# A change to a kernel

A Trainium2 kernel in raw Bass. Each change is traced through the code before it is run; then its result is given, and at the end why.

## The inputs

From the reference program:

~~~python
kernel_name = 'mk_dlrm_tower_d1_rec_r8_5eaf27'
~~~

The reference program's inputs, by name, type and shape:

~~~text
r_dense_x: float32 [2048, 128]
ids: int32 [2048, 26]
tbl_0: float32 [125000, 128]
tbl_1: float32 [1000, 128]
tbl_2: float32 [1000, 128]
tbl_3: float32 [12500, 128]
tbl_4: float32 [12500, 128]
tbl_5: float32 [1000, 128]
tbl_6: float32 [1250, 128]
tbl_7: float32 [1000, 128]
tbl_8: float32 [1000, 128]
tbl_9: float32 [1250, 128]
tbl_10: float32 [1000, 128]
tbl_11: float32 [1000, 128]
tbl_12: float32 [12500, 128]
tbl_13: float32 [12500, 128]
tbl_14: float32 [1250, 128]
tbl_15: float32 [1250, 128]
tbl_16: float32 [1000, 128]
tbl_17: float32 [1250, 128]
tbl_18: float32 [12500, 128]
tbl_19: float32 [12500, 128]
tbl_20: float32 [1000, 128]
tbl_21: float32 [1250, 128]
tbl_22: float32 [1250, 128]
tbl_23: float32 [1250, 128]
tbl_24: float32 [1250, 128]
tbl_25: float32 [12500, 128]
W_top1: float32 [479, 512]
b_top1: float32 [512]
W_top2: float32 [512, 256]
b_top2: float32 [256]
W_top3: float32 [256, 1]
~~~

## The kernel

This version passes the check below. Parts that the changes do not touch are left out, as marked.

~~~python
import concourse.bass as bass
from concourse import mybir
from contextlib import ExitStack
def dlrm_tower(nc, dense, ids, tables, w1, b1, w2, b2, w3, out):
    fp32, f32r = mybir.dt.float32, mybir.dt.float32r
    fp16, i32 = mybir.dt.float16, mybir.dt.int32
    ALU = mybir.AluOpType
    ACT = mybir.ActivationFunctionType
    P = 128
    B, D = dense.shape
    NF = len(tables)
    F = NF + 1
    FP = 32
    TILES = B // P
    SUPER = TILES // 2
    SB = 2 * P
    N1, N2 = w1.shape[1], w2.shape[1]
    PAIRS = F * (F - 1) // 2
    ZC = 3
    ZB = 3
    ZN = [F - 1 - i for i in range(0, F - 1, ZB)]
    ZAT = [ZB * sum(ZN[:b]) for b in range(len(ZN))]
    ZK = ZB * sum(ZN) // ZC
    assert ZK * ZC == ZB * sum(ZN) and ZK <= P
    QUADS = P // 4
    LOOKUPS = [[1, 2], [7, 8], [10, 11], [5, 16]]
    ONEHOT = [f for group in LOOKUPS for f in group]
    GROUPS = [[0, 3, 6, 9], [12, 13, 14, 15], [17, 18, 19], [20, 21, 22, 23], [4], [24, 25, NF]]
    SLOTS = [f for group in GROUPS for f in group]
    GATHERED = [f for f in SLOTS if f != NF]
    PARTS = [[0, 1, 2], [3], [4, 5]]
    IN_PART = [sum(f != NF for g in part for f in GROUPS[g]) for part in PARTS]
    DENSE_SLOT = SLOTS.index(NF)
    NG, NO = len(GATHERED), len(ONEHOT)
    ROWS = tables[ONEHOT[0]].shape[0]
    CH = 8
    RP = ROWS // CH
    RS = RP // 16 * 16
    NL = len(LOOKUPS)
    AT = [sum(len(x) for x in LOOKUPS[:g]) for g in range(NL)]
    HOTS = 3
    RING = 3
    assert (SUPER - 2) % RING == 0
    def slot(phase, t):
        return (2 * phase + t) % RING
    def first_tile(phase):
        return 0 if slot(phase, 0) < slot(phase, 1) else 1
    W1Z_RUNS = []
    row = 0
    for i in range(F - 1):
        at, left = ZAT[i // ZB] + i % ZB * ZN[i // ZB], F - 1 - i
        while left:
            n = min(left, ZK - at % ZK)
            W1Z_RUNS.append((at // ZK, at % ZK, row, n))
            at, row, left = at + n, row + n, left - n
    GP = 8
    QG = QUADS // GP
    assert QG * 4 * F <= 512
    assert sorted(ONEHOT + SLOTS) == list(range(F)) and all(tables[f].shape[0] == ROWS for f in ONEHOT)
    ROWT = [[("rows", t, g) for g in range(len(GROUPS))] for t in range(2)]
    PER = 2 * len(GROUPS)
    assert PER % 2 == 0
    def fill_of(s, name):
        n = name[1] if name[0] == "ids" else NL + len(GROUPS) * name[1] + name[2]
        return n % 2, s * (PER // 2) + n // 2 + 1
    ctx = ExitStack()
    with ctx:
        def sb(name, shape, dt):
            return ctx.enter_context(nc.sbuf_tensor(name, shape, dt))
        def pb(name, shape, dt):
            return ctx.enter_context(nc.psum_tensor(name, shape, dt))
        def sem(name):
            return ctx.enter_context(nc.semaphore(name))
# ... lines 74 to 84 left out
        slots_flat = [features[:, i].rearrange("p c f -> p (c f)") for i in range(RING)]
        ids_raw = slots_flat[0][:, 0:TILES * NF].bitcast(i32).rearrange("p (t f) -> p t f", t=TILES)
        ids_half = slots_flat[0][:, TILES * NF:TILES * NF + SB // 2].bitcast(fp16).rearrange("p (t k) -> p t k", t=2)[:, :, 0:SUPER * NO]
        denseT = sb("denseT", [P, RING, SB], fp32)
        gram_sb = sb("gram_sb", [P, 2, F, QUADS], fp32)
        grams, gramsT = gram_sb[:, 0], gram_sb[:, 1]
# ... lines 91 to 93 left out
        h1 = sb("h1", [P, N1 // P, SB], fp32)
        h2 = sb("h2", [P, 2, N2], fp32)
# ... lines 96 to 98 left out
        def place(flat, n):
            return flat[0:RP, n * CH * D:(n + 1) * CH * D].rearrange("p (k d) -> p k d", k=CH)
        rows1 = rows[:, 1].rearrange("p g d -> p (g d)")
        ROWS_PLACES, SLOT_PLACES = 2, P * FP // (CH * D)
# ... lines 103 to 107 left out
        w1z_hi = sb("w1z_hi", [ZK, ZC, N1], f32r)
        w1z_lo = sb("w1z_lo", [ZK, ZC, N1], f32r)
        w1d = sb("w1d", [P, N1], fp32)
        w2_sb = sb("w2_sb", [P, N1 // P, N2], fp32)
        w3_rows = sb("w3_rows", [P, N2], fp32)
        b1_sb = sb("b1_sb", [P, N1 // P], fp32)
        b2_rows = sb("b2_rows", [P, N2], fp32)
        ids_dram = nc.dram_tensor("ids_dram", (SUPER * NO, SB), fp16, kind="Internal").ap()
        fillp = [pb(f"fillp{i}", [P, 512], fp32) for i in range(2)]
        lookp = [pb(f"lookp{i}", [P, 512], fp32) for i in range(2)]
        gramp = [pb(f"gramp{i}", [P, 512], fp32) for i in range(2)]
        mlpp = pb("mlpp", [P, 2, 512], fp32)
        idsp = mlpp[0:SUPER * NO, 0, 0:P].bitcast(fp16)
        zp = [mlpp[0:ZK, 1, 0:ZC * P], gramp[1][0:ZK, 0:ZC * P]]
        ids_loaded = sem("ids_loaded")
        gather_ids_loaded = sem("gather_ids_loaded")
        table_loaded = [sem(f"table_loaded{k}") for k in range(NO)]
        w1z_loaded = sem("w1z_loaded")
        w1z_zeroed = sem("w1z_zeroed")
        weights_loaded = sem("weights_loaded")
        rows_gathered = [[sem(f"rows_gathered{i}_{part}") for part in range(len(PARTS))] for i in range(2)]
# ... lines 129 to 142 left out
        z_filled = sem("z_filled")
        zT_hi_ready = sem("zT_hi_ready")
        zT_lo_ready = sem("zT_lo_ready")
# ... lines 146 to 153 left out
        gram_filled = sem("gram_filled")
        gram_drained = sem("gram_drained")
        gram_turned = sem("gram_turned")
# ... lines 157 to 159 left out
        h2_filled = sem("h2_filled")
        h2_ready = sem("h2_ready")
        ids_stored = sem("ids_stored")
        ids_spread = sem("ids_spread")
        ids_shifted = sem("ids_shifted")
        y_ready = sem("y_ready")
        block = ctx.enter_context(nc.Block())
        def wait_filled(eng, s, name):
            bank, count = fill_of(s, name)
            eng.wait_ge(bank_filled[bank], count)
            return bank
        def wait_drained(eng, s, name):
            bank, count = fill_of(s, name)
            eng.wait_ge(bank_drained[bank], count)
        ID_RUNS = []
        for phase in range(RING):
# ... lines 176 to 180 left out
        def run_of(fs):
            return slice(fs[0], fs[-1] + 1, fs[1] - fs[0] if len(fs) > 1 else 1)
        dense_v = dense.rearrange("(p t) d -> p t d", t=TILES)
        @block.sync
        def _(sp):
            ids_v = ids.rearrange("(p t) f -> p t f", t=TILES)
            sp.dma_start(gather_ids[:, :, :], ids_v).then_inc(gather_ids_loaded, 16)
            for at, tiles in ID_RUNS:
                sp.dma_start(ids_raw[:, at, :], ids_v[:, tiles, :]).then_inc(ids_loaded, 16)
            def load_dense(t, tile):
                sp.dma_start(rows[:, t, DENSE_SLOT, :], dense_v[:, tile, :]).then_inc(dense_loaded[t], 16)
            for k, f in enumerate(ONEHOT):
                rows_v = tables[f].rearrange("(p k) d -> p k d", k=CH)
                sp.dma_start(table_raw[k][0:RS], rows_v[0:RS]).then_inc(table_loaded[k], 16)
                sp.dma_start(table_raw[k][RS:RP], rows_v[RS:RP]).then_inc(table_loaded[k], 16)
                if k < 2:
                    load_dense(k, k)
            sp.dma_start(w1d[:, :], w1[PAIRS:PAIRS + D, :]).then_inc(weights_loaded, 16)
            sp.dma_start(w2_sb[:, :, :], w2.rearrange("(c p) n -> p c n", p=P)).then_inc(weights_loaded, 16)
            sp.dma_start(w3_rows[:, :], bass.AP(w3.tensor, w3.offset, [[0, P], [1, N2]])).then_inc(weights_loaded, 16)
            sp.dma_start(b1_sb[:, :], b1.rearrange("(c p) -> p c", p=P),
                         allow_slow_non_contiguous=True).then_inc(weights_loaded, 16)
            sp.dma_start(b2_rows[:, :], bass.AP(b2.tensor, b2.offset, [[0, P], [1, N2]])).then_inc(weights_loaded, 16)
            sp.wait_ge(ids_ready, 1)
            sp.dma_start(ids_dram, ids_rows[0:SUPER * NO, :]).then_inc(ids_stored, 16)
            sp.wait_ge(ids_stored, 16)
            def spread_ids(u):
                sp.wait_ge(onehot_built, u * NO)
                row = ids_dram[bass.ds(u * NO, NO), :]
                sp.dma_start(ids_all[0:RP].rearrange("p g j c -> p (g j) c"),
                             bass.AP(row.tensor, row.offset, [[0, RP], [SB, NO], [1, SB]])).then_inc(ids_spread, 16)
            spread_ids(1)
            sp.wait_ge(w1z_zeroed, 2)
            for c, at, row, n in W1Z_RUNS:
                sp.dma_start(w1z_raw[c][at:at + n, :], w1[row:row + n, :]).then_inc(w1z_loaded, 16)
            for s in range(1, SUPER):
                for t in range(2):
                    wait_drained(sp, s - 1, ROWT[t][-1])
                    load_dense(t, bass.ds(s * 2 + t, 1))
                    if t == 0 and s < SUPER - 1:
                        spread_ids(s + 1)
            sp.wait_ge(y_ready, SUPER)
            sp.dma_start(out.rearrange("(p t) o -> p (t o)", t=TILES), y[:, :]).then_inc(out_stored, 16)
            sp.wait_ge(out_stored, 16)
        WEIGHTS = 5 * 16
        @block.gpsimd
        def _(pool):
            pool.memset(ids_rows[:, :].bitcast(fp32), 0.0).then_inc(ids_rows_zeroed, 1)
            pool.wait_ge(zeroed, 1)
            pool.affine_select(out=ident[:, :], in_=ident[:, :], compare_op=ALU.not_equal, fill=1.0,
                               base=0, pattern=[[-1, P]], channel_multiplier=1).then_inc(ident_made, 1)
            pool.iota(minus_row[:, :], [[0, 1]], base=0, channel_multiplier=-CH,
                      allow_small_or_imprecise_dtypes=True).then_inc(rows_numbered, 1)
            pool.wait_ge(gather_ids_loaded, 16)
            def gather(t, s):
                pool.sem_inc(gather_begun, 1)
                for part, groups in enumerate(PARTS):
                    for f in [f for g in groups for f in GROUPS[g] if f != NF]:
                        pool.indirect_dma_start(
                            rows[:, t, SLOTS.index(f), :], None, tables[f],
                            bass.IndirectOffsetOnAxis(ap=gather_ids[:, s * 2 + t, f:f + 1], axis=0)).then_inc(rows_gathered[t][part], 16)
            gather(0, 0)
            pool.wait_ge(lo_ready, ROWS_PLACES)
            gather(1, 0)
            for s in range(1, SUPER):
                for t in range(2):
                    wait_drained(pool, s - 1, ROWT[t][-1])
                    gather(t, s)
        @block.tensor
        def _(pe):
            def open_fill(s, name):
                bank, count = fill_of(s, name)
                if not isinstance(count, int) or count > 1:
                    pe.wait_ge(bank_drained[bank], count - 1)
                return bank
            def ids_fill(it, s, g):
                bank = open_fill(it, ("ids", g))
                for j in range(len(LOOKUPS[g])):
                    row = ident16[:, bass.ds(s * NO + AT[g] + j, 1)].to_broadcast([P, P])
                    last = pe.matmul(fillp[bank][:, j * SB:(j + 1) * SB], row, ids_rows[:, :], start=True, stop=True)
                last.then_inc(bank_filled[bank], 1)
            def lookup_part(s, k, n):
                g = max(x for x in range(NL) if AT[x] <= k)
                j = k - AT[g]
                half, c0 = n // 2, n % 2 * (CH // 2)
                first = isinstance(s, int) and s == 0
                if n == 0:
                    pe.wait_ge(onehot_half, s * NO + k + 1)
                    if first:
                        pe.wait_ge(hi_ready, k + 1)
                    if j == 0 and not (first and g < 2):
                        pe.wait_ge(lookup_drained, s * NL + g - 1)
                elif n == 1:
                    pe.wait_ge(onehot_built, s * NO + k + 1)
                elif n == 2 and first:
                    pe.wait_ge(lo_ready, k + 1)
                table = (table_hi, table_lo)[half]
                for c in range(c0, c0 + CH // 2):
                    last = pe.matmul(lookp[g % 2][:, j * SB:(j + 1) * SB], table[:, k, c, :], onehot[:, k % HOTS, c, :],
                                     start=(half == 0 and c == 0), stop=(half == 1 and c == CH - 1))
                if n == 3:
                    last.then_inc(looked_up, 1)
            def lookup(s, g):
                for j in range(len(LOOKUPS[g])):
                    for n in range(4):
                        lookup_part(s, AT[g] + j, n)
            def rows_fill(s, t, g):
                bank = open_fill(s, ("rows", t, g))
                part = [g in groups for groups in PARTS].index(True)
                if g == PARTS[part][0]:
                    pe.wait_ge(rows_gathered[t][part], (s + 1) * (16 * IN_PART[part]))
                if g == len(GROUPS) - 1:
                    pe.wait_ge(dense_loaded[t], (s + 1) * 16)
                slot = sum(len(x) for x in GROUPS[:g])
                for j in range(len(GROUPS[g])):
                    last = pe.transpose(fillp[bank][:, j * D:(j + 1) * D], rows[:, t, slot + j, :], ident[:, :])
                last.then_inc(bank_filled[bank], 1)
            def z_fill(s, t):
                pe.wait_ge(z_packed, s * 2 + t + 1)
                for c in range(ZC):
                    last = pe.transpose(zp[t][:, c * P:(c + 1) * P], z[:, t, c * ZK:(c + 1) * ZK], ident[:, :])
                last.then_inc(z_filled, 1)
            def features_ready(s, t):
                for name in ROWT[t][-2:]:
                    wait_drained(pe, s, name)
                pe.wait_ge(lookup_drained, s * NL + NL)
            def gram(s, phase, t, groups):
                for g in groups:
                    if g >= 2:
                        pe.wait_ge(gram_drained, (s * 2 + t) * GP + g - 1)
                    elif g == 0 and not (isinstance(s, int) and s == 0 and t == 0):
                        pe.wait_ge(gram_drained, (s * 2 + t) * GP)
                    for q in range(QG):
                        at = 4 * (g * QG + q)
                        quad = features[:, slot(phase, t), at:at + 4, :]
                        last = pe.matmul(gramp[g % 2][:, q * 4 * F:(q + 1) * 4 * F],
                                         quad.rearrange("d j f -> d (j f)"), quad[:, :, 0:F], start=True, stop=True)
                    last.then_inc(gram_filled, 1)
            def units(n):
                return mlpp[:, n // 2, n % 2 * SB:(n % 2 + 1) * SB]
            def layer1_dense(phase, half):
                for n in (2 * half, 2 * half + 1):
                    pe.matmul(units(n), w1d[:, n * P:(n + 1) * P], denseT[:, phase, :],
                              start=(n % 2 == 0), stop=False, skip_group_check=True)
            def layer1(n):
                for c in range(ZC):
                    for w, zT in ((w1z_hi, zT_hi), (w1z_hi, zT_lo), (w1z_lo, zT_hi)):
                        last = pe.matmul(units(n), w[:, c, n * P:(n + 1) * P], zT[:, c, :],
                                         start=False, stop=(c == ZC - 1 and w is w1z_lo), skip_group_check=True)
                if n % 2 == 1:
                    last.then_inc(h1_filled, 1)
            def layer2(u, t, half):
                for c in (2 * half, 2 * half + 1):
                    if t == 0 and c % 2 == 0:
                        pe.wait_ge(h1_ready, u * 2 + c // 2 + 1)
                    last = pe.matmul(mlpp[:, 0, t * N2:(t + 1) * N2], h1[:, c, t * P:(t + 1) * P], w2_sb[:, c, :],
                                     start=(c == 0), stop=(c == N1 // P - 1))
                if t == 1 and half == 1:
                    last.then_inc(h2_filled, 1)
            def next_layer1(u):
                pe.wait_ge(h2_ready, u + 1)
            def gram_beside_lookups(s, phase, t):
                parts = [(k, n) for k in range(t * NO // 2, (t + 1) * NO // 2) for n in range(4)]
                gram(s, phase, t, (0,))
                for g in range(1, GP):
                    gram(s, phase, t, (g,))
                    for k, n in parts[2 * (g - 1):2 * g if g < GP - 1 else len(parts)]:
                        lookup_part(s + 1, k, n)
            def superblock(s, phase):
                mlp = not (isinstance(s, int) and s == 0)
                ahead = not (isinstance(s, int) and s == SUPER - 1)
                if mlp:
                    before = (phase - 1) % RING
                    rows_fill(s, 0, 0)
                    rows_fill(s, 0, 1)
                    layer1_dense(before, 0)
                    rows_fill(s, 0, 2)
                    z_fill(s - 1, 1)
                for g in (3, 4, 5):
                    rows_fill(s, 0, g)
                if mlp:
                    pe.wait_ge(zT_lo_ready, s * 2)
                    layer1_dense(before, 1)
                    for n in range(N1 // P):
                        layer1(n)
                features_ready(s, 0)
                if not ahead:
                    gram(s, phase, 0, (0, 1))
                    layer2(s - 1, 0, 0)
                    gram(s, phase, 0, (2, 3))
                    layer2(s - 1, 0, 1)
                    gram(s, phase, 0, (4, 5))
                    layer2(s - 1, 1, 0)
                    gram(s, phase, 0, (6, 7))
                    for g in range(4):
                        rows_fill(s, 1, g)
                    layer2(s - 1, 1, 1)
                    z_fill(s, 0)
                    rows_fill(s, 1, 4)
                    rows_fill(s, 1, 5)
                    next_layer1(s - 1)
                    features_ready(s, 1)
                    gram(s, phase, 1, (0, 1, 2))
                    layer1_dense(phase, 0)
                    gram(s, phase, 1, (3, 4))
                    pe.wait_ge(zT_lo_ready, s * 2 + 1)
                    layer1_dense(phase, 1)
                    gram(s, phase, 1, (5, 6, 7))
                    z_fill(s, 1)
                    pe.wait_ge(zT_lo_ready, s * 2 + 2)
                    for n in range(N1 // P):
                        layer1(n)
                    for t in range(2):
                        for half in range(2):
                            layer2(s, t, half)
                    return
                gram_beside_lookups(s, phase, 0)
                rows_fill(s, 1, 0)
                rows_fill(s, 1, 1)
                if mlp:
                    layer2(s - 1, 0, 0)
                rows_fill(s, 1, 2)
                if mlp:
# ... lines 404 to 430 left out
            pe.wait_ge(pads_zeroed, 2)
            superblock(0, 0)
            pe.wait_ge(pads_zeroed, RING)
            pe.wait_ge(w1z_hi_ready, 1)
            pe.wait_ge(w1z_lo_ready, 1)
            pe.wait_ge(weights_loaded, WEIGHTS)
            with pe.Fori(0, (SUPER - 2) // RING) as i:
                for n in range(1, RING + 1):
                    superblock(i * RING + n, n % RING)
            superblock(SUPER - 1, (SUPER - 1) % RING)
        @block.scalar
        def _(act):
            def copy(o, i):
                return act.activation(o, i, ACT.Copy)
            def drain_rows(s, phase, t, g):
                bank = wait_filled(act, s, ("rows", t, g))
                dst = features[:, slot(phase, t)].rearrange("d (q j) f -> d f j q", j=4)
                src = fillp[bank][:, :].rearrange("d (f j q) -> d f j q", j=4, q=QUADS)
                fs = GROUPS[g]
                def copy_rows(fs):
                    if run_of(fs).step > 1 or len(fs) == 1:
                        return copy(dst[:, run_of(fs)], src[:, 0:len(fs)])
                    return copy(dst.rearrange("d f j q -> d j q f")[:, :, :, run_of(fs)],
                                src[:, 0:len(fs)].rearrange("d f j q -> d j q f"))
                if NF in fs:
                    copy_rows(fs)
                    at = fs.index(NF) * P
                    last = copy(denseT[:, phase, t * P:(t + 1) * P], fillp[bank][:, at:at + P])
                else:
                    last = copy_rows(fs)
                last.then_inc(bank_drained[bank], 1)
            def drain_gram(s, t, g):
                act.wait_ge(gram_filled, s * (2 * GP) + GP * t + g + 1)
                for j in range(4):
                    src = gramp[g % 2][32 * j:32 * j + 32, 0:QG * 4 * F].rearrange("f (q c) -> f c q", q=QG)
                    last = copy(grams[32 * j:32 * j + 32, :, g * QG:(g + 1) * QG], src[:, j * F:(j + 1) * F])
                last.then_inc(gram_drained, 1)
            def drain_ids(it, g):
                bank = wait_filled(act, it, ("ids", g))
                n = len(LOOKUPS[g]) * SB
                act.activation(ids_all[:, g].rearrange("p j c -> p (j c)")[:, 0:n], fillp[bank][:, 0:n], ACT.Identity,
                               bias=minus_row[:, :]).then_inc(bank_drained[bank], 1)
            def drain_lookup(s, phase, g):
                act.wait_ge(looked_up, s * NO + AT[g] + len(LOOKUPS[g]))
                a, b = sorted((slot(phase, 0), slot(phase, 1)))
                dst = features[:, a:b + 1:b - a][:, :, :, run_of(LOOKUPS[g])]
                n = len(LOOKUPS[g])
                copy(dst, lookp[g % 2][:, 0:n * SB].rearrange("d (f t c) -> d t c f", f=n, t=2)).then_inc(lookup_drained, 1)
            def high_z(s, t):
                act.wait_ge(z_filled, s * 2 + t + 1)
                copy(zT_hi[:, :, t * P:(t + 1) * P],
                     zp[t].rearrange("k (c n) -> k c n", c=ZC)).then_inc(zT_hi_ready, 1)
            def relu1(u, half):
                act.wait_ge(h1_filled, u * 2 + half + 1)
                for n in (2 * half, 2 * half + 1):
                    last = act.activation(h1[:, n, :], mlpp[:, half, n % 2 * SB:(n % 2 + 1) * SB],
                                          ACT.Relu, bias=b1_sb[:, n:n + 1])
                last.then_inc(h1_ready, 1)
            def high_w1z():
                act.wait_ge(w1z_loaded, 16 * len(W1Z_RUNS))
                for c in range(ZC):
                    last = copy(w1z_hi[:, c], w1z_raw[c])
                last.then_inc(w1z_hi_ready, 1)
            def drain_grams(s, t, groups):
                if groups[0] == 0 and not (isinstance(s, int) and s == 0 and t == 0):
                    act.wait_ge(gram_turned, s * 2 + t)
                for g in groups:
                    drain_gram(s, t, g)
            def superblock(s, phase):
                mlp = not (isinstance(s, int) and s == 0)
                ahead = not (isinstance(s, int) and s == SUPER - 1)
                after = (phase + 1) % RING
                if mlp:
                    for g in range(3):
                        drain_rows(s, phase, 0, g)
                    high_z(s - 1, 1)
                for g in (3, 4, 5):
                    drain_rows(s, phase, 0, g)
                if mlp:
                    relu1(s - 1, 0)
                    relu1(s - 1, 1)
                drain_grams(s, 0, range(GP))
                if ahead:
                    drain_lookup(s + 1, after, 0)
                    drain_lookup(s + 1, after, 1)
                if not mlp:
                    high_w1z()
                for g in range(4):
                    drain_rows(s, phase, 1, g)
                if not ahead:
                    high_z(s, 0)
                drain_rows(s, phase, 1, 4)
                drain_rows(s, phase, 1, 5)
                if ahead:
                    high_z(s, 0)
                    drain_grams(s, 1, range(0, 6))
                    drain_lookup(s + 1, after, 2)
                    drain_grams(s, 1, range(6, GP))
                    drain_lookup(s + 1, after, 3)
                else:
                    drain_grams(s, 1, range(GP))
            act.wait_ge(rows_numbered, 1)
            act.wait_ge(ids_transposed, 1)
            act.wait_ge(ids_rows_zeroed, 1)
            copy(ids_rows[0:SUPER * NO, :].rearrange("k (t q j) -> k t j q", j=4, q=QUADS),
                 idsp.rearrange("k (t j q) -> k t j q", j=4, q=QUADS)).then_inc(ids_ready, 1)
            for k in range(NO):
                if k in AT:
                    drain_ids(0, AT.index(k))
                act.wait_ge(table_loaded[k], 32)
                copy(table_hi[:, k], table_raw[k]).then_inc(hi_ready, 1)
                if k in (3, 5):
                    drain_lookup(0, 0, k // 2 - 1)
            drain_lookup(0, 0, NL - 2)
            for g in range(3):
                drain_rows(0, 0, 0, g)
            drain_lookup(0, 0, NL - 1)
            act.wait_ge(lo_ready, NO)
            superblock(0, 0)
            act.wait_ge(w1z_lo_ready, 1)
            with act.Fori(0, (SUPER - 2) // RING) as i:
                for n in range(1, RING + 1):
                    superblock(i * RING + n, n % RING)
            superblock(SUPER - 1, (SUPER - 1) % RING)
            high_z(SUPER - 1, 1)
            relu1(SUPER - 1, 0)
            relu1(SUPER - 1, 1)
        @block.vector
        def _(dve):
            def build(s, k):
                g = max(x for x in range(NL) if AT[x] <= k)
                j = k - AT[g]
                if isinstance(s, int) and s == 0:
                    if j == 0:
                        wait_drained(dve, 0, ("ids", g))
                elif k == 0:
                    dve.wait_ge(ids_spread, s * 16)
                    numbers = ids_all[0:RP].rearrange("p g j c -> p (g j c)")
                    dve.tensor_scalar(numbers, numbers, minus_row[0:RP, :], None, ALU.add).then_inc(ids_shifted, 1)
                    dve.wait_ge(ids_shifted, s)
                if k >= HOTS:
                    dve.wait_ge(looked_up, s * NO + k - HOTS + 1)
                elif k == 0 and not (isinstance(s, int) and s == 0):
                    dve.wait_ge(looked_up, s * NO)
                for c in range(CH):
                    last = dve.tensor_scalar(onehot[:, k % HOTS, c, :], ids_all[0:RP, g, j, :],
                                             float(c), None, ALU.is_equal)
                    if c == CH // 2 - 1:
                        last.then_inc(onehot_half, 1)
                        dve.wait_ge(onehot_half, s * NO + k + 1)
                last.then_inc(onehot_built, 1)
                dve.wait_ge(onehot_built, s * NO + k + 1)
            def pack(s, t):
                dve.wait_ge(gram_drained, (s * 2 + t + 1) * GP)
                if not (isinstance(s, int) and s == 0 and t == 0):
                    dve.wait_ge(z_packed, s * 2 + t)
                dve.transpose(gramsT[:, :, :].rearrange("p g f -> p (g f)"),
                              grams[:, :, :].rearrange("p g q -> p (g q)")).then_inc(gram_turned, 1)
                dve.wait_ge(gram_turned, s * 2 + t + 1)
                if not (isinstance(s, int) and s == 0):
                    dve.wait_ge(z_filled, s * 2 + t - 1)
                flat = gramsT[:, :, :].rearrange("p g f -> p (g f)")
                for b, n in enumerate(ZN):
                    at = ZB * b * FP + ZB * b + 1
                    rows_b = bass.AP(flat.tensor, flat.offset + at, [flat.ap[0], [FP + 1, ZB], [1, n]])
                    last = dve.tensor_copy(z[:, t, ZAT[b]:ZAT[b] + ZB * n].rearrange("p (r n) -> p r n", r=ZB), rows_b)
                last.then_inc(z_packed, 1)
            def low_z(s, t):
                dve.wait_ge(zT_hi_ready, s * 2 + t + 1)
                dve.tensor_tensor(zT_lo[:, :, t * P:(t + 1) * P], zp[t].rearrange("k (c n) -> k c n", c=ZC),
                                  zT_hi[:, :, t * P:(t + 1) * P], ALU.subtract).then_inc(zT_lo_ready, 1)
            def layer3(u):
                dve.wait_ge(h2_filled, u + 1)
                bias = bass.AP(b2_rows[:, :].tensor, b2_rows[:, :].offset, [b2_rows[:, :].ap[0], [0, 2], [1, N2]])
                dve.tensor_tensor(h2[:, :, :], mlpp[:, 0, :].rearrange("p (t n) -> p t n", t=2), bias,
                                  ALU.add).then_inc(h2_ready, 1)
                dve.wait_ge(h2_ready, u + 1)
                for t in range(2):
                    last = dve.scalar_tensor_tensor(h2[:, t, :], h2[:, t, :], 0.0, w3_rows[:, :], ALU.max, ALU.mult,
                                                    accum_out=y[:, bass.ds(u * 2 + t, 1)])
                last.then_inc(y_ready, 1)
            def low_w1z():
                dve.wait_ge(w1z_hi_ready, 1)
                for c in range(ZC):
                    last = dve.tensor_tensor(w1z_lo[:, c], w1z_raw[c], w1z_hi[:, c], ALU.subtract)
                last.then_inc(w1z_lo_ready, 1)
            def superblock(s):
                mlp = not (isinstance(s, int) and s == 0)
                ahead = not (isinstance(s, int) and s == SUPER - 1)
                if mlp:
                    low_z(s - 1, 1)
                if ahead:
                    for k in range(6):
                        build(s + 1, k)
                pack(s, 0)
                if not mlp:
                    low_w1z()
                low_z(s, 0)
                if mlp:
                    layer3(s - 1)
                if ahead:
                    build(s + 1, 6)
                    build(s + 1, 7)
                pack(s, 1)
            dve.memset(ident[:, :], 0.0).then_inc(zeroed, 1)
            dve.wait_ge(ident_made, 1)
            dve.tensor_copy(ident16[:, :], ident[:, :]).then_inc(ident16_made, 1)
            dve.wait_ge(ident16_made, 1)
            dve.wait_ge(ids_loaded, 16 * len(ID_RUNS))
# ... lines 640 to 642 left out
            def split(k):
                dve.wait_ge(hi_ready, k + 1)
                dve.tensor_tensor(table_lo[:, k], table_raw[k], table_hi[:, k], ALU.subtract).then_inc(lo_ready, 1)
            dve.wait_ge(ids_transposed, 1)
            for i in (0, 1):
                dve.memset(features[:, i, :, F:FP], 0.0).then_inc(pads_zeroed, 1)
            for k in range(NO):
                split(k)
                build(0, k)
            dve.wait_ge(lo_ready, NO)
            dve.memset(features[:, 2, :, F:FP], 0.0).then_inc(pads_zeroed, 1)
            dve.memset(h1[:, :, :], 0.0).then_inc(w1z_zeroed, 1)
            dve.memset(h2[:, :, :], 0.0).then_inc(w1z_zeroed, 1)
            superblock(0)
            with dve.Fori(0, (SUPER - 2) // RING) as i:
                for n in range(1, RING + 1):
                    superblock(i * RING + n)
            superblock(SUPER - 1)
            low_z(SUPER - 1, 1)
            layer3(SUPER - 1)
_TABLES = [f"tbl_{i}" for i in range(26)]
_INS = ["r_dense_x", "ids"] + _TABLES + ["W_top1", "b_top1", "W_top2", "b_top2", "W_top3"]
def kernel(**inputs):
    import numpy as _np
    import concourse.bacc as _bacc
    from concourse import mybir as _mybir
    from concourse.bass_utils import run_bass_kernel_spmd as _run
    nc = _bacc.Bacc("TRN2", target_bir_lowering=False, num_devices=1)
    arrays, args = {}, {}
    for name in _INS:
        a = _np.ascontiguousarray(inputs[name])
        arrays[f"in_{name}"] = a
        args[name] = nc.dram_tensor(f"in_{name}", a.shape, _mybir.dt.from_np(a.dtype), kind="ExternalInput").ap()
    out = nc.dram_tensor("out_y", (arrays["in_r_dense_x"].shape[0], 1), _mybir.dt.float32, kind="ExternalOutput").ap()
    dlrm_tower(nc, args["r_dense_x"], args["ids"], [args[n] for n in _TABLES],
               args["W_top1"], args["b_top1"], args["W_top2"], args["b_top2"], args["W_top3"], out)
    r = _run(nc, [arrays], core_ids=[0])
    return r.results[0]["out_y"]
~~~

## The check

Each version is built for the chip and then run in the instruction-level simulator with its race detector on. The run must end, and the outputs must be finite and agree with the reference within bounds. A version can fail by a data race, a semaphore race, a deadlock, NaN or inf, wrong values, a read of memory that it has not written, or a refusal by the build. The simulator fills memory that was never written with NaN and refuses most reads of bytes that still belong to an earlier tile.

## Change 1, to the kernel above

~~~diff
--- before.py
+++ after.py
@@ -55,6 +55,7 @@
             at, row, left = at + n, row + n, left - n
     GP = 8
     QG = QUADS // GP
+    GW = [FP, FP, FP, F - 1]
     assert QG * 4 * F <= 512
     assert sorted(ONEHOT + SLOTS) == list(range(F)) and all(tables[f].shape[0] == ROWS for f in ONEHOT)
     ROWT = [[("rows", t, g) for g in range(len(GROUPS))] for t in range(2)]
@@ -119,6 +120,11 @@
         mlpp = pb("mlpp", [P, 2, 512], fp32)
         idsp = mlpp[0:SUPER * NO, 0, 0:P].bitcast(fp16)
         zp = [mlpp[0:ZK, 1, 0:ZC * P], gramp[1][0:ZK, 0:ZC * P]]
+        spare = slots_flat[[x for x in range(RING) if x not in (slot((SUPER - 1) % RING, 0), slot((SUPER - 1) % RING, 1))][0]]
+        w1z = spare[0:ZK, 0:ZC * N1].rearrange("p (c n) -> p c n", c=ZC)
+        zT = spare[0:ZK, ZC * N1:ZC * (N1 + SB)].rearrange("p (t c n) -> p t c n", t=2, c=ZC)
+        tile_h1p = [lookp[0], mlpp[:, 1, :]]
+        tile_h2p = [lookp[1][:, 0:N2], mlpp[:, 0, 0:N2]]
         ids_loaded = sem("ids_loaded")
         gather_ids_loaded = sem("gather_ids_loaded")
         table_loaded = [sem(f"table_loaded{k}") for k in range(NO)]
@@ -163,6 +169,14 @@
         ids_spread = sem("ids_spread")
         ids_shifted = sem("ids_shifted")
         y_ready = sem("y_ready")
+        grams_zeroed = sem("grams_zeroed")
+        gram_drained_dve = sem("gram_drained_dve")
+        w1z_joined = sem("w1z_joined")
+        zT_ready = sem("zT_ready")
+        tile_h1_filled = sem("tile_h1_filled")
+        tile_h1_ready = sem("tile_h1_ready")
+        tile_h2_filled = sem("tile_h2_filled")
+        tile_h2_ready = sem("tile_h2_ready")
         block = ctx.enter_context(nc.Block())
         def wait_filled(eng, s, name):
             bank, count = fill_of(s, name)
@@ -219,7 +233,7 @@
                     load_dense(t, bass.ds(s * 2 + t, 1))
                     if t == 0 and s < SUPER - 1:
                         spread_ids(s + 1)
-            sp.wait_ge(y_ready, SUPER)
+            sp.wait_ge(y_ready, SUPER + 1)
             sp.dma_start(out.rearrange("(p t) o -> p (t o)", t=TILES), y[:, :]).then_inc(out_stored, 16)
             sp.wait_ge(out_stored, 16)
         WEIGHTS = 5 * 16
@@ -263,7 +277,7 @@
                 g = max(x for x in range(NL) if AT[x] <= k)
                 j = k - AT[g]
                 half, c0 = n // 2, n % 2 * (CH // 2)
-                first = isinstance(s, int) and s == 0
+                first = s == 0
                 if n == 0:
                     pe.wait_ge(onehot_half, s * NO + k + 1)
                     if first:
@@ -306,15 +320,18 @@
                 pe.wait_ge(lookup_drained, s * NL + NL)
             def gram(s, phase, t, groups):
                 for g in groups:
-                    if g >= 2:
+                    if g >= 2 and s * 2 + t == TILES - 1:
+                        pe.wait_ge((gram_drained, gram_drained_dve)[g % 2], (1 - g % 2) * (s * 2 + t) * GP + g // 2)
+                    elif g >= 2:
                         pe.wait_ge(gram_drained, (s * 2 + t) * GP + g - 1)
-                    elif g == 0 and not (isinstance(s, int) and s == 0 and t == 0):
+                    elif g == 0 and s + t > 0:
                         pe.wait_ge(gram_drained, (s * 2 + t) * GP)
                     for q in range(QG):
                         at = 4 * (g * QG + q)
                         quad = features[:, slot(phase, t), at:at + 4, :]
-                        last = pe.matmul(gramp[g % 2][:, q * 4 * F:(q + 1) * 4 * F],
-                                         quad.rearrange("d j f -> d (j f)"), quad[:, :, 0:F], start=True, stop=True)
+                        last = pe.matmul(gramp[g % 2][0:sum(GW), q * 4 * F:(q + 1) * 4 * F],
+                                         quad.rearrange("d j f -> d (j f)")[:, 0:sum(GW)], quad[:, :, 0:F],
+                                         start=True, stop=True)
                     last.then_inc(gram_filled, 1)
             def units(n):
                 return mlpp[:, n // 2, n % 2 * SB:(n % 2 + 1) * SB]
@@ -337,6 +354,24 @@
                                      start=(c == 0), stop=(c == N1 // P - 1))
                 if t == 1 and half == 1:
                     last.then_inc(h2_filled, 1)
+            def tile_dense(phase, t):
+                for n in range(N1 // P):
+                    pe.matmul(tile_h1p[t][:, n * P:(n + 1) * P], w1d[:, n * P:(n + 1) * P],
+                              denseT[:, phase, t * P:(t + 1) * P], start=(n == 0), stop=False, skip_group_check=True)
+            def tile_layer1(t, half):
+                pe.wait_ge(w1z_joined, 1)
+                pe.wait_ge(zT_ready, t + 1)
+                for n in (2 * half, 2 * half + 1):
+                    for c in range(ZC):
+                        last = pe.matmul(tile_h1p[t][:, n * P:(n + 1) * P], w1z[:, c, n * P:(n + 1) * P], zT[:, t, c, :],
+                                         start=False, stop=(c == ZC - 1), skip_group_check=True)
+                last.then_inc(tile_h1_filled, 1)
+            def tile_layer2(t):
+                for c in range(N1 // P):
+                    pe.wait_ge(tile_h1_ready, t * 2 + c // 2 + 1)
+                    last = pe.matmul(tile_h2p[t], h1[:, c, t * P:(t + 1) * P], w2_sb[:, c, :],
+                                     start=(c == 0), stop=(c == N1 // P - 1))
+                last.then_inc(tile_h2_filled, 1)
             def next_layer1(u):
                 pe.wait_ge(h2_ready, u + 1)
             def gram_beside_lookups(s, phase, t):
@@ -347,8 +382,8 @@
                     for k, n in parts[2 * (g - 1):2 * g if g < GP - 1 else len(parts)]:
                         lookup_part(s + 1, k, n)
             def superblock(s, phase):
-                mlp = not (isinstance(s, int) and s == 0)
-                ahead = not (isinstance(s, int) and s == SUPER - 1)
+                mlp = s > 0
+                ahead = s < SUPER - 1
                 if mlp:
                     before = (phase - 1) % RING
                     rows_fill(s, 0, 0)
@@ -371,28 +406,26 @@
                     layer2(s - 1, 0, 1)
                     gram(s, phase, 0, (4, 5))
                     layer2(s - 1, 1, 0)
-                    gram(s, phase, 0, (6, 7))
+                    gram(s, phase, 0, (6,))
+                    layer2(s - 1, 1, 1)
+                    gram(s, phase, 0, (7,))
                     for g in range(4):
                         rows_fill(s, 1, g)
-                    layer2(s - 1, 1, 1)
                     z_fill(s, 0)
+                    tile_dense(phase, 0)
                     rows_fill(s, 1, 4)
                     rows_fill(s, 1, 5)
+                    tile_layer1(0, 0)
+                    features_ready(s, 1)
+                    gram(s, phase, 1, range(GP))
                     next_layer1(s - 1)
-                    features_ready(s, 1)
-                    gram(s, phase, 1, (0, 1, 2))
-                    layer1_dense(phase, 0)
-                    gram(s, phase, 1, (3, 4))
-                    pe.wait_ge(zT_lo_ready, s * 2 + 1)
-                    layer1_dense(phase, 1)
-                    gram(s, phase, 1, (5, 6, 7))
+                    tile_dense(phase, 1)
+                    tile_layer1(0, 1)
+                    tile_layer2(0)
                     z_fill(s, 1)
-                    pe.wait_ge(zT_lo_ready, s * 2 + 2)
-                    for n in range(N1 // P):
-                        layer1(n)
-                    for t in range(2):
-                        for half in range(2):
-                            layer2(s, t, half)
+                    tile_layer1(1, 0)
+                    tile_layer1(1, 1)
+                    tile_layer2(1)
                     return
                 gram_beside_lookups(s, phase, 0)
                 rows_fill(s, 1, 0)
@@ -434,10 +467,8 @@
             pe.wait_ge(w1z_hi_ready, 1)
             pe.wait_ge(w1z_lo_ready, 1)
             pe.wait_ge(weights_loaded, WEIGHTS)
-            with pe.Fori(0, (SUPER - 2) // RING) as i:
-                for n in range(1, RING + 1):
-                    superblock(i * RING + n, n % RING)
-            superblock(SUPER - 1, (SUPER - 1) % RING)
+            for s in range(1, SUPER):
+                superblock(s, s % RING)
         @block.scalar
         def _(act):
             def copy(o, i):
@@ -461,9 +492,12 @@
                 last.then_inc(bank_drained[bank], 1)
             def drain_gram(s, t, g):
                 act.wait_ge(gram_filled, s * (2 * GP) + GP * t + g + 1)
+                if s + t + g == 0:
+                    act.wait_ge(grams_zeroed, 1)
                 for j in range(4):
-                    src = gramp[g % 2][32 * j:32 * j + 32, 0:QG * 4 * F].rearrange("f (q c) -> f c q", q=QG)
-                    last = copy(grams[32 * j:32 * j + 32, :, g * QG:(g + 1) * QG], src[:, j * F:(j + 1) * F])
+                    at = slice(FP * j, FP * j + GW[j])
+                    src = gramp[g % 2][at, 0:QG * 4 * F].rearrange("f (q c) -> f c q", q=QG)
+                    last = copy(grams[at, :, g * QG:(g + 1) * QG], src[:, j * F:(j + 1) * F])
                 last.then_inc(gram_drained, 1)
             def drain_ids(it, g):
                 bank = wait_filled(act, it, ("ids", g))
@@ -480,6 +514,15 @@
                 act.wait_ge(z_filled, s * 2 + t + 1)
                 copy(zT_hi[:, :, t * P:(t + 1) * P],
                      zp[t].rearrange("k (c n) -> k c n", c=ZC)).then_inc(zT_hi_ready, 1)
+            def copy_z(s, t):
+                act.wait_ge(z_filled, s * 2 + t + 1)
+                copy(zT[:, t], zp[t].rearrange("k (c n) -> k c n", c=ZC)).then_inc(zT_ready, 1)
+            def tile_relu1(t, half):
+                act.wait_ge(tile_h1_filled, t * 2 + half + 1)
+                for n in (2 * half, 2 * half + 1):
+                    last = act.activation(h1[:, n, t * P:(t + 1) * P], tile_h1p[t][:, n * P:(n + 1) * P],
+                                          ACT.Relu, bias=b1_sb[:, n:n + 1])
+                last.then_inc(tile_h1_ready, 1)
             def relu1(u, half):
                 act.wait_ge(h1_filled, u * 2 + half + 1)
                 for n in (2 * half, 2 * half + 1):
@@ -492,13 +535,13 @@
                     last = copy(w1z_hi[:, c], w1z_raw[c])
                 last.then_inc(w1z_hi_ready, 1)
             def drain_grams(s, t, groups):
-                if groups[0] == 0 and not (isinstance(s, int) and s == 0 and t == 0):
+                if groups[0] == 0 and s + t > 0:
                     act.wait_ge(gram_turned, s * 2 + t)
                 for g in groups:
                     drain_gram(s, t, g)
             def superblock(s, phase):
-                mlp = not (isinstance(s, int) and s == 0)
-                ahead = not (isinstance(s, int) and s == SUPER - 1)
+                mlp = s > 0
+                ahead = s < SUPER - 1
                 after = (phase + 1) % RING
                 if mlp:
                     for g in range(3):
@@ -518,7 +561,7 @@
                 for g in range(4):
                     drain_rows(s, phase, 1, g)
                 if not ahead:
-                    high_z(s, 0)
+                    copy_z(s, 0)
                 drain_rows(s, phase, 1, 4)
                 drain_rows(s, phase, 1, 5)
                 if ahead:
@@ -528,7 +571,12 @@
                     drain_grams(s, 1, range(6, GP))
                     drain_lookup(s + 1, after, 3)
                 else:
-                    drain_grams(s, 1, range(GP))
+                    tile_relu1(0, 0)
+                    drain_grams(s, 1, range(0, GP, 2))
+                    tile_relu1(0, 1)
+                    copy_z(s, 1)
+                    tile_relu1(1, 0)
+                    tile_relu1(1, 1)
             act.wait_ge(rows_numbered, 1)
             act.wait_ge(ids_transposed, 1)
             act.wait_ge(ids_rows_zeroed, 1)
@@ -548,19 +596,14 @@
             act.wait_ge(lo_ready, NO)
             superblock(0, 0)
             act.wait_ge(w1z_lo_ready, 1)
-            with act.Fori(0, (SUPER - 2) // RING) as i:
-                for n in range(1, RING + 1):
-                    superblock(i * RING + n, n % RING)
-            superblock(SUPER - 1, (SUPER - 1) % RING)
-            high_z(SUPER - 1, 1)
-            relu1(SUPER - 1, 0)
-            relu1(SUPER - 1, 1)
+            for s in range(1, SUPER):
+                superblock(s, s % RING)
         @block.vector
         def _(dve):
             def build(s, k):
                 g = max(x for x in range(NL) if AT[x] <= k)
                 j = k - AT[g]
-                if isinstance(s, int) and s == 0:
+                if s == 0:
                     if j == 0:
                         wait_drained(dve, 0, ("ids", g))
                 elif k == 0:
@@ -570,7 +613,7 @@
                     dve.wait_ge(ids_shifted, s)
                 if k >= HOTS:
                     dve.wait_ge(looked_up, s * NO + k - HOTS + 1)
-                elif k == 0 and not (isinstance(s, int) and s == 0):
+                elif k == 0 and s > 0:
                     dve.wait_ge(looked_up, s * NO)
                 for c in range(CH):
                     last = dve.tensor_scalar(onehot[:, k % HOTS, c, :], ids_all[0:RP, g, j, :],
@@ -581,13 +624,16 @@
                 last.then_inc(onehot_built, 1)
                 dve.wait_ge(onehot_built, s * NO + k + 1)
             def pack(s, t):
-                dve.wait_ge(gram_drained, (s * 2 + t + 1) * GP)
-                if not (isinstance(s, int) and s == 0 and t == 0):
+                last_tile = s * 2 + t == TILES - 1
+                dve.wait_ge(gram_drained, (s * 2 + t + 1) * GP - last_tile * GP // 2)
+                if last_tile:
+                    dve.wait_ge(gram_drained_dve, GP // 2)
+                if s + t > 0:
                     dve.wait_ge(z_packed, s * 2 + t)
                 dve.transpose(gramsT[:, :, :].rearrange("p g f -> p (g f)"),
                               grams[:, :, :].rearrange("p g q -> p (g q)")).then_inc(gram_turned, 1)
                 dve.wait_ge(gram_turned, s * 2 + t + 1)
-                if not (isinstance(s, int) and s == 0):
+                if s > 0:
                     dve.wait_ge(z_filled, s * 2 + t - 1)
                 flat = gramsT[:, :, :].rearrange("p g f -> p (g f)")
                 for b, n in enumerate(ZN):
@@ -614,23 +660,48 @@
                 for c in range(ZC):
                     last = dve.tensor_tensor(w1z_lo[:, c], w1z_raw[c], w1z_hi[:, c], ALU.subtract)
                 last.then_inc(w1z_lo_ready, 1)
+            def join_w1z():
+                for c in range(ZC):
+                    last = dve.tensor_tensor(w1z[:, c], w1z_hi[:, c], w1z_lo[:, c], ALU.add)
+                last.then_inc(w1z_joined, 1)
+            def drain_gram(g):
+                dve.wait_ge(gram_filled, (TILES - 1) * GP + g + 1)
+                for j in range(4):
+                    at = slice(FP * j, FP * j + GW[j])
+                    src = gramp[g % 2][at, 0:QG * 4 * F].rearrange("f (q c) -> f c q", q=QG)
+                    last = dve.tensor_copy(grams[at, :, g * QG:(g + 1) * QG], src[:, j * F:(j + 1) * F])
+                last.then_inc(gram_drained_dve, 1)
+            def tile_layer3(t):
+                dve.wait_ge(y_ready, SUPER - 1 + t)
+                dve.wait_ge(tile_h2_filled, t + 1)
+                dve.tensor_tensor(h2[:, t, :], tile_h2p[t], b2_rows[:, :], ALU.add).then_inc(tile_h2_ready, 1)
+                dve.wait_ge(tile_h2_ready, t + 1)
+                dve.scalar_tensor_tensor(h2[:, t, :], h2[:, t, :], 0.0, w3_rows[:, :], ALU.max, ALU.mult,
+                                         accum_out=y[:, TILES - 2 + t:TILES - 1 + t]).then_inc(y_ready, 1)
             def superblock(s):
-                mlp = not (isinstance(s, int) and s == 0)
-                ahead = not (isinstance(s, int) and s == SUPER - 1)
+                mlp, ahead = s > 0, s < SUPER - 1
                 if mlp:
                     low_z(s - 1, 1)
-                if ahead:
-                    for k in range(6):
-                        build(s + 1, k)
+                if not ahead:
+                    join_w1z()
+                    layer3(s - 1)
+                    pack(s, 0)
+                    for g in range(1, GP, 2):
+                        drain_gram(g)
+                    pack(s, 1)
+                    tile_layer3(0)
+                    tile_layer3(1)
+                    return
+                for k in range(6):
+                    build(s + 1, k)
                 pack(s, 0)
                 if not mlp:
                     low_w1z()
                 low_z(s, 0)
                 if mlp:
                     layer3(s - 1)
-                if ahead:
-                    build(s + 1, 6)
-                    build(s + 1, 7)
+                build(s + 1, 6)
+                build(s + 1, 7)
                 pack(s, 1)
             dve.memset(ident[:, :], 0.0).then_inc(zeroed, 1)
             dve.wait_ge(ident_made, 1)
@@ -650,16 +721,13 @@
                 split(k)
                 build(0, k)
             dve.wait_ge(lo_ready, NO)
+            dve.memset(grams[FP * 3:P, :, :], 0.0).then_inc(grams_zeroed, 1)
             dve.memset(features[:, 2, :, F:FP], 0.0).then_inc(pads_zeroed, 1)
             dve.memset(h1[:, :, :], 0.0).then_inc(w1z_zeroed, 1)
             dve.memset(h2[:, :, :], 0.0).then_inc(w1z_zeroed, 1)
             superblock(0)
-            with dve.Fori(0, (SUPER - 2) // RING) as i:
-                for n in range(1, RING + 1):
-                    superblock(i * RING + n)
-            superblock(SUPER - 1)
-            low_z(SUPER - 1, 1)
-            layer3(SUPER - 1)
+            for s in range(1, SUPER):
+                superblock(s)
 _TABLES = [f"tbl_{i}" for i in range(26)]
 _INS = ["r_dense_x", "ids"] + _TABLES + ["W_top1", "b_top1", "W_top2", "b_top2", "W_top3"]
 def kernel(**inputs):
~~~

### Trace

**Step 1. The hunks in order.**
- `GW = [FP, FP, FP, F - 1]`: a new constant, [32, 32, 32, 26], sum 122.
- `spare`, `w1z`, `zT`: views of one ring slot of `features`. `tile_h1p`, `tile_h2p`: views of `lookp[0]`, `lookp[1]` and both `mlpp` banks.
- Eight new semaphores. The final `y_ready` wait becomes SUPER + 1.
- PE `gram`: lhsT cut to 122 columns, output to 122 partitions, split drain waits on the last tile.
- PE `tile_dense`, `tile_layer1`, `tile_layer2`, and a new order in the last superblock.
- The three `Fori` loops become Python loops.
- ACT `drain_gram` uses `GW[j]`. `copy_z` and `tile_relu1` are added, and ACT drains only even groups on the last tile.
- DVE gets `join_w1z`, `drain_gram` for odd groups, `tile_layer3`, a new last superblock, and a memset of `grams[96:128]`.

**Step 2. Unrolled loops.** `first = s == 0`, `mlp = s > 0` and `ahead = s < SUPER - 1` have their old values for integer s. `superblock(s, s % RING)` equals the old phase n % RING, since s = 3i + n. Indices such as `bass.ds(u * 2 + t, 1)` become constants. Superblock is partly left out; its non-last tail cannot be read here. The unrolling itself changes nothing.

**Step 3. Spare slot: is it still read?** (SUPER - 2) % 3 == 0 gives last phase 1, with slots 2 and 0, so the spare is slot 1. It was last used by superblock SUPER-2 (phase 0, slots 0 and 1). `join_w1z` follows `low_z(s - 1, 1)`, which waits on `zT_hi_ready`; that follows `z_filled` from `z_fill(s - 1, 1)`, which PE issues after the grams of s - 1. The Trainium skill's page on TensorE states that matmuls start and complete in program order, so the reads are over. `copy_z` writes later still. Size: 3·(512 + 256) = 2304 of 128·32 = 4096 elements. `w1z` and `zT` are written under `w1z_joined` and `zT_ready`, both awaited in `tile_layer1`. Closed.

**Step 4. PSUM reuse in the last superblock.** `tile_dense(phase, 0)` writes `lookp[0]`, and `tile_layer2(0)` writes `lookp[1]`. `features_ready` waited `lookup_drained >= s * NL + NL`, and no later lookup exists.
`tile_dense(phase, 1)` writes `mlpp` bank 1, which held `zp[0]`. PE has passed `tile_layer1(0, 0)`, whose `zT_ready >= 1` follows the ACT read of `zp[0]`. The older units 2 and 3 in that bank were read by `relu1(s - 1, 1)`, awaited through `h1_ready` in `layer2(s - 1, 0, 1)` before `z_fill(s, 0)`.
`tile_h2p[1]` is bank 0, and `next_layer1(s - 1)` waits `h2_ready` first. In each `tile_h1p` bank only n = 0 has `start`; the later columns find cleared bits and overwrite, then accumulate, which the skill's PSUM page allows for disjoint columns. Closed.

**Step 5. Split drains.** On the last tile g = 0 waits for `gram_drained >= (TILES - 1) * GP`. For g = 2 the wait is that plus 1, ACT's drain of g = 0; for g = 6 it is plus 3, the drain of g = 4. For g = 3 the wait is `gram_drained_dve >= 1`, DVE's drain of g = 1; for g = 7 it is 3. `pack` waits `TILES * GP - 4` and 4. `z_fill(s, 1)` reuses `gramp[1]` only after `z_packed`, hence after all odd drains. Before overwriting `grams`, ACT waits `gram_turned`, and DVE has awaited `gram_turned` inside `pack(s, 0)`. ACT and DVE alternate banks, and their q-ranges are disjoint. Closed.

**Step 6. Can the last superblock hang?** DVE reaches `layer3(s - 1)` and needs `h2_filled`; PE issues `layer2(s - 1, 1, 1)` before gram group 7, needing only ACT drains of earlier groups. DVE then packs tile 0, PE does `z_fill(s, 0)`, ACT `copy_z(s, 0)`, then rows 4 and 5. ACT waits in `tile_relu1(0, 0)` for `tile_layer1(0, 0)`, which needs `w1z_joined` and `zT_ready >= 1`, both already on their way. The gram drains, `tile_relu1(0, 1)`, `tile_layer2(0)` and `z_fill(s, 1)` follow in compatible orders; `tile_layer2(1)` closes. `y_ready`: SUPER - 1 from `layer3`, plus two, equals SUPER + 1. No cycle.

**Step 7. h1 and h2 reuse.** `tile_relu1` writes `h1` columns of its tile after `tile_h1_filled`, which PE posts after every `layer2(s - 1, ...)` read. `tile_layer3` awaits `y_ready >= SUPER - 1`, so `layer3` is finished with `h2`. Closed.

**Step 8. Does width 122 keep all gram rows that are needed?** lhsT is `quad.rearrange("d j f -> d (j f)")[:, 0:sum(GW)]`, columns 32j + f. F = 27, so features are f = 0..26. For j = 3, column 96 + 26 = 122 is feature 26, and the slice 0:122 ends at column 121. Matmul output partition 122 is therefore not produced. The drain agrees: `slice(96, 122)`. Partition 122 of `grams` keeps the value of `dve.memset(grams[FP * 3:P, :, :], 0.0)`, guarded by `grams_zeroed`, so the read is of initialized zeros, not NaN.

**Step 9. Is that row used?** `dve.transpose` turns 32×32 blocks: `gramsT[32j + q, c, f] = grams[32j + f, c, q]`. `pack` reads start `ZB*b*33 + 1` with row step 33 and n = 26 - 3b. For i = 3b + r that is c = i, f = i + 1 .. 26 + r. For b = 0, r = 0: f = 1..26. So f = 26 is read for every i up to 25.

Could its weight be zero? `W1Z_RUNS` places F - 1 - i rows of `w1` for each i; for i = 0 that is 26 rows, against f = 1..26. The last is the pair (i, 26), a real weight row. Only f = 27 and 28 meet the zero padding rows.

Could symmetry supply it? The product of i and 26 also sits at row f = i, column c = 26, but `pack` stops at c = 25 and looks only above the diagonal. No other line fills it.

**Step 10. Extent.** Partition block j = 3 holds samples with (q, j = 3), a quarter of each 128-row tile. For those 32 samples all 26 pairs with feature NF (the dense vector) become 0, in every tile. The dense path through `denseT` and `w1d` is intact, but z lacks 26 dot products over 128 dimensions. The first layer then differs for a quarter of the outputs; the result is finite.

**Step 11. Weighing.** The waits, banks and aliases traced in steps 3 to 7 close. The lost feature-26 row at j = 3 occurs on every schedule and every tile, with zeros in its place. No shape is refused: 122 partitions starting at 0, drains starting at 0, 32, 64 and 96, all in bounds. The forecast is finite outputs that disagree with the reference on a quarter of the samples.

Verdict before the run: it gives wrong values (chance of passing: 4 in 100).

### Result

The version failed with a data race.

~~~text
PsumBankConflict: PSUM bank conflict (core 0): Activation READ(mlpp) and the earlier PE WRITE(mlpp) both use PSUM bank 7, partitions 0-31, and nothing orders them: the earlier instruction is PE instruction #2270 and engine Activation is only synchronized with PE instructions through #2264.
Prior Instruction I-3894 :  PE Matmult out=[dt.float32@mlpp_set+896:[[1024, 128], [1, 128]]] in=[dt.float32@features_set+6272:[[12288, 126], [1, 128]], dt.float32@features_set+5504:[[12288, 126], [1, 128]]] start_tensor_calc=False stop_tensor_calc=True tile_size=(128, 128) tile_position=(0, 0)  update:S[tile_h1_filled]++1
Current Instruction I-4928 : ACT Activation wait:S[tile_h1_filled]>=3 out=[dt.float32@h1_set+128:[[1024, 128], [1, 128]]] in=[dt.float32@mlpp_set+512:[[1024, 128], [1, 128]], dt.float32@b1_sb_set:[[4, 128], [1, 1]], 1, 0] func=ActivationFunctionType.Relu 
~~~

## Trying a fix

ACT reads PSUM bank 7 at `mlpp_set+512`, unit 0 of tile 1, after `tile_h1_filled>=3`. PE's #2270 writes `mlpp_set+896`, unit 3, in that bank. `tile_layer1(1, 0)` issues six matmuls and posts 3 at #2264; six more of `tile_layer1(1, 1)` follow with no wait on ACT. The added `tile_relu1(1, 0)` may therefore read during those writes. Tile 0 is safe: group 2 waits for an ACT drain behind `tile_relu1(0, 0)` before PE writes `lookp[0]` again. Tile 1's first ReLU must await count 4; a PE wait would also do, but changing the count adds no instruction. Separately, steps 8 and 9 rightly found feature 26 missing at j = 3, hidden behind this stop: letting `GW` end in `F` restores it.

~~~diff
--- before.py
+++ after.py
@@ -56,5 +56,5 @@
     GP = 8
     QG = QUADS // GP
-    GW = [FP, FP, FP, F - 1]
+    GW = [FP, FP, FP, F]
     assert QG * 4 * F <= 512
     assert sorted(ONEHOT + SLOTS) == list(range(F)) and all(tables[f].shape[0] == ROWS for f in ONEHOT)
@@ -519,5 +519,5 @@
                 copy(zT[:, t], zp[t].rearrange("k (c n) -> k c n", c=ZC)).then_inc(zT_ready, 1)
             def tile_relu1(t, half):
-                act.wait_ge(tile_h1_filled, t * 2 + half + 1)
+                act.wait_ge(tile_h1_filled, t * 2 + max(half, t) + 1)
                 for n in (2 * half, 2 * half + 1):
                     last = act.activation(h1[:, n, t * P:(t + 1) * P], tile_h1p[t][:, n * P:(n + 1) * P],
~~~

The counts become 1 and 2 for tile 0, and 4 twice for tile 1. PE posts 4 without needing either ReLU of tile 1, so no cycle arises. Width 123 computes and drains partition 122; the zeroed partitions above it still supply the padding. The remaining risk is a fault in the short tail after the reported read, or numerical disagreement from the joined weights, whose storage declaration is left out. Both look unlikely. Chance of passing: 90 in 100.

The patched version passed the check.

The run confirms the patched version in the simulator (it was not run on a chip). The count cures the race. The words "with no wait on ACT" are too broad: `tile_layer1(1, 1)` repeats the wait for `zT_ready`, which ACT posts, but `copy_z(s, 1)` posts that count before `tile_relu1(1, 0)`, so it does not order the writes against that read. The new count gives up the overlap of tile 1's first ReLU with `tile_layer1(1, 1)`; a separate bank for each half would keep that overlap, so "must await count 4" is too strong. The count hunk was never run without the `GW` hunk, so no run shows what width 122 would give.

## Why change 1 failed

The deciding rule is from the Trainium skill's PSUM page: two engines may not use one bank and quadrant at the same time, even at different columns. Before the change `units(n)` uses `mlpp[:, n // 2, ...]`, one bank per half. On a chip, if the accesses overlap, that page measures `PSUM_COLLISION` and wrong reads for a TensorE write against a ScalarE read.

The trace in hindsight. Step 4 went wrong. It tested `tile_h1p` for earlier users and for `has_written` ("disjoint columns. Closed."), but not for ACT reading one half while PE fills the other. Disjoint columns settle accumulation only, not collisions. Setting `last.then_inc(tile_h1_filled, 1)` beside the consecutive calls of `tile_layer1` for tile 1 would have shown it. Step 11's claim that the banks close is therefore false.

Step 9 has a smaller slip: `pack` does not stop at c = 25, because for b = 8, r = 2 it reads c = 26 at f = 27 and 28. Those two meet only padding rows, so the step's conclusion stands.

The fault of steps 8 to 10 stands on paper but was not run to a comparison: the race stopped the failing version first, and the patched version mends both. The trace saw a real fault but missed the one that the run reported.

To carry over. When a layer's output is repacked into one PSUM bank but still handed over in halves, check whether the reader of the first half is ordered against the writer of the second. Disjoint columns do not prevent a bank conflict between two engines; another bank, another quadrant or an order between the accesses does.
